# A change to a kernel

A Trainium2 kernel in raw Bass. Each change is traced through the code before it is run; then its result is given, and at the end why.

## The inputs

From the reference program:

~~~python
kernel_name = 'mk_vit_tower_postln_d2_tok_img512_r4_1fc5e0'
~~~

The reference program's inputs, by name, type and shape:

~~~text
x: float32 [32, 3, 96, 96]
L0_tok_W_main: float32 [64, 768]
L0_tok_b_main: float32 [64]
L0_tok_W_sx: float32 [16, 768]
L0_tok_b_sx: float32 [16]
L0_tok_W_sy: float32 [16, 768]
L0_tok_b_sy: float32 [16]
L0_tok_ln_g: float32 [128]
L0_tok_ln_b: float32 [128]
L0_attn_ke_w1: float32 [128, 128]
L0_attn_ke_b1: float32 [128]
L0_attn_ke_w2: float32 [128, 64]
L0_attn_ke_b2: float32 [64]
L0_attn_qe_w1: float32 [128, 128]
L0_attn_qe_b1: float32 [128]
L0_attn_qe_w2: float32 [128, 64]
L0_attn_qe_b2: float32 [64]
L0_attn_amp_w: float32 [128, 64]
L0_attn_amp_b: float32 [64]
L0_attn_v_w: float32 [128, 128]
L0_attn_v_b: float32 [128]
L0_attn_ln_g: float32 [128]
L0_attn_ln_b: float32 [128]
L0_attn_out_w: float32 [128, 128]
L0_attn_out_b: float32 [128]
L0_ffn_gamma: float32 [128]
L0_ffn_beta: float32 [128]
L0_ffn_Wd: float32 [64, 128, 128]
L0_ffn_spline_bases: float32 [64, 128, 16]
L0_ffn_spline_slopes: float32 [64, 128, 16]
L0_ffn_Wu: float32 [64, 128, 128]
L0_ffn_scale: float32 [64]
L1_attn_W_qkvb: float32 [1544, 128]
L1_attn_W_o: float32 [128, 512]
L1_attn_ln_g: float32 [128]
L1_attn_ln_b: float32 [128]
L1_ffn_gate_w: float32 [8, 128]
L1_ffn_w1: float32 [8, 512, 128]
L1_ffn_w2: float32 [8, 128, 512]
L1_ffn_w3: float32 [8, 512, 128]
L1_ffn_sw1: float32 [512, 128]
L1_ffn_sw2: float32 [128, 512]
~~~

## The kernel

This version passes the check below. Parts that the changes do not touch are left out, as marked.

~~~python
from contextlib import ExitStack
import concourse.bass as bass
from concourse import mybir
from concourse.alu_op_type import AluOpType as ALU
F32 = mybir.dt.float32
BF16 = mybir.dt.bfloat16
I32 = mybir.dt.int32
U8 = mybir.dt.uint8
ACT = mybir.ActivationFunctionType
X = mybir.AxisListType.X
D = 128
NIMG, NPATCH = 32, 36
TI = 11
PI = 3 * NPATCH
NI = TI * PI
NT = 9
N = NT * 128
# ... lines 18 to 23 left out
NH, HD = 8, 64
TURNS = 3 * HD + 1
INNER = 512
NOV = NT - 1
GRP = 4
# ... lines 29 to 35 stand in the diff
COLS = ["tok_bias", "ke_b1", "qe_b1", "ke_b2", "qe_b2", "amp_b", "ln_g", "ln_b", "gamma", "beta"]
def places():
    at, o = {}, 0
    for n, w in CONST:
# ... lines 40 to 42 left out
CAT, NCONST = places()
def vit_kernel(nc, A, out, stop=99, dbg=None):
    with ExitStack() as ctx:
        def sb(name, shape, dt=F32):
            return ctx.enter_context(nc.sbuf_tensor(name, shape, dt))
        cst = sb("cst", [128, NCONST])
        C = {n: cst[:, a:b] for n, (a, b) in CAT.items()}
# ... lines 50 to 59 left out
        regW = sb("regW", [128, 2 * E0 * 128])
        wd, wu = regW[:, 0:E0 * 128], regW[:, E0 * 128:]
        W1 = E1 * INNER
        w1, w3, w2 = regW[:, 0:W1], regW[:, W1:2 * W1], regW[:, 2 * W1:3 * W1]
# ... lines 64 to 67 left out
        w_heads = regW[:, 4608:4608 + 2 * NH * TURNS].rearrange("p (s x) -> p s x", x=TURNS)
        vbw = sb("vbw", [128, 512 + NH])
# ... lines 70 to 72 left out
        ball = sb("ball", [128, 4 * NI + 2 * (N + 128)])
        B = [ball[:, i * NI:(i + 1) * NI] for i in range(4)]
        B += [ball[:, 4 * NI + i * (N + 128):4 * NI + (i + 1) * (N + 128)] for i in range(2)]
# ... lines 76 to 90 left out
        key = sb("key", [128, NT, E0])
# ... lines 92 to 94 left out
        rk = sb("rk", [128, NT, E0])
# ... lines 96 to 108 left out
        def by_head(t):
            return t.rearrange("p (h e) -> p h e", h=NH)
        featT = regA[:, 0:6 * 2 * 12 * 65].rearrange("p (r s c x) -> p r s c x", r=6, s=2, x=65)
        xT = regW[:, 8192:8192 + N]
# ... lines 113 to 132 stand in the diff
        sg = regA[:, 4608:5632].rearrange("p (u i) -> p u i", u=2)
        gg = regA[:, 5632:6656].rearrange("p (u i) -> p u i", u=2)
        ov1 = regW[:, 13312:16384].rearrange("p (u w i) -> p u w i", u=2, w=3)
# ... lines 136 to 141 left out
        unperm = [regW[:, k * N:(k + 1) * N] for k in range(4)] + [fifth[:]]
        unperm += [B[i][:, 0:N] for i in (1, 2, 0, 5)]
        ps = ctx.enter_context(nc.psum_tensor("ps", [128, 4096], F32))
        def bank(b, n=512, p=128):
            return ps[0:p, b * 512:b * 512 + n]
        S = {}
# ... lines 148 to 153 left out
             "retr_ready", "h1_ready", "z1_ready", "tab_rest", "y_final", "sig_ready", "key_ps")
        sems("parts_high", "parts_rest", "parts_mid", "parts_low", "oh_ready", "rank_ps", "cnt_ready", "start_ps", "route_cols", "rows_ps", "pair_cols", "late_ps", "slots_ready", "pairs_ps", "pairs_ready",
             "perm_made", "perm_used", "unperm_made", "unsort_ps", "unsort_used", "tile_var", "tile_rstd", "hb_ready", "twice_ready", "sorted_ready", "win_ps", "upper_ps", "win_copied", "upper_copied", "upper_ready", "merged", "u_ready", "cell_ready", "first_cells", "ov0_ready", "yT_ps",
# ... lines 157 to 163 stand in the diff
        block = ctx.enter_context(nc.Block())
        count = {}
# ... lines 166 to 178 left out
        def done(eng, ins, name):
            post(ins, name)
            eng.wait_ge(S[name], count[name])
# ... lines 182 to 195 left out
            return job_bank(n)
        def job_bank(n):
# ... lines 198 to 205 stand in the diff
        UNITS = []
        for g in range(3):
            if g:
                UNITS += [("sum", g - 1, 1)]
            for h in range(NH):
# ... lines 211 to 213 left out
                if h == 4:
                    UNITS += [("sum", g, 0)]
# ... lines 216 to 225 stand in the diff
        NORM = {bk: NT + n + 1 for n, bk in enumerate(NORMS)}
        ACT_HALVES = {3: (0, 1), 4: (0, 1), 5: (0, 1), 6: (1,), 7: (1,), 8: (1,)}
# ... lines 228 to 234 left out
        def upto(eng, name, n):
            if n > 0:
                eng.wait_ge(S[name], n)
# ... lines 238 to 241 left out
        def _(sp):
            def load(dst, src, name):
                sp.dma_start(dst, src).then_inc(S[name], 16)
# ... lines 245 to 256 left out
            load(scale_row[:], A["scale"].partition_broadcast(128), "in_const")
# ... lines 258 to 262 left out
            sp.wait_ge(S["tok_ps"], 6)
            load(tab[0:E0, :], A["tab"], "in_tab")
            load(tab[E0:128, :], A["tab"], "in_tab")
            if stop > 3:
                for dst, n in ((sw1, "sw1"), (sw2, "sw2")):
                    load(dst, A[n], "in_ffn")
                sp.wait_ge(S["win_copied"], (HG + LG) * GRP)
# ... lines 270 to 278 stand in the diff
            if stop < 5:
                for n, v in (("in_wd", 16), ("in_wu", 16), ("in_att", 16), ("in_tab", 32), ("in_qkv", 48)):
                    sp.wait_ge(S[n], v)
            if stop == 1:
                sp.wait_ge(S["h0_ready"], 3)
                sp.dma_start(dbg[0:PI, :], HA[0:PI, :, :].rearrange("p a b -> p (a b)")).then_inc(S["stored"], 16)
            elif stop == 2:
                wait_used(sp, JOB["h1B", 2])
                sp.dma_start(dbg[:, 0:N], HB[:, 0:NT, :].rearrange("p a b -> p (a b)")).then_inc(S["stored"], 16)
            elif stop == 3:
                sp.wait_ge(S["h2_ready"], NT)
                sp.dma_start(dbg[:, 0:N], HA[:, 0:NT, :].rearrange("p a b -> p (a b)")).then_inc(S["stored"], 16)
            elif stop == 4:
                sp.wait_ge(S["h3_ready"], NT)
                sp.dma_start(dbg[:, 0:N], HB[:, 0:NT, :].rearrange("p a b -> p (a b)")).then_inc(S["stored"], 16)
            else:
                sp.wait_ge(S["y_final"], NT)
                sp.dma_start(out, HA[:, 0:NT, :]).then_inc(S["stored"], 16)
            sp.wait_ge(S["stored"], 16)
        @block.tensor
        def _(pe):
            I = C["ident"]
# ... lines 301 to 308 left out
            def job(what, g):
# ... lines 310 to 313 left out
                elif n >= 6:
                    pe.wait_ge(S["tok_used"], 3)
                elif n >= 2:
                    pe.wait_ge(S["tok_used"], 2)
                return job_bank(n)
            def tiles_T(what, g, src, p, groups, w):
                a, b = groups[g]
                o = job(what, g)
                for t in range(a, b):
                    last = nc.tensor.transpose(ps[:, o + (t - a) * w:o + (t - a) * w + w], src[0:p, t, :], I[0:p, 0:p])
# ... lines 324 to 438 left out
            def position_rows(o):
                for j in range(NT):
                    last = nc.tensor.matmul(ps[:, o + j * 128:o + (j + 1) * 128], pos[:, j:j + 1].to_broadcast([128, 128]),
                                            I, start=True, stop=True)
# ... lines 443 to 473 left out
                        nc.tensor.matmul(ps[0:NOV, o:o + E], late.to_broadcast([E, NOV]), C["triI"][0:E, 0:E], start=True, stop=True)
# ... lines 475 to 580 left out
            def tokens_T(g):
# ... lines 582 to 585 left out
                for t in range(a, b):
                    o = XT_BANK[g] * 512 + (t - a) * 128
                    last = nc.tensor.transpose(ps[:, o:o + 128], HA[:, t, :], I)
                post(last, "xT_ps")
# ... lines 590 to 594 left out
            def next_unit(*what):
                n = UNIT[what]
                assert n == count.get("unit_ps", 0)
                upto(pe, "unit_used", n - 1)
                return n
            def project_features(g, h, side):
                a, b = GROUPS[g]
                n = next_unit(SIDE[side], g, h)
                if h == 0 and side == 0:
                    pe.wait_ge(S["xT_done"], g + 1)
                w = w_heads[:, side * NH + h, :]
# ... lines 606 to 608 left out
            def gram(g, h):
                k = g * NH + h
# ... lines 611 to 614 left out
                upto(pe, "gram_used", k)
# ... lines 616 to 624 left out
            def query_sums(g, half):
                n = next_unit("sum", g, half)
                pe.wait_ge(S["unit_used"], UNIT["q", g, 4 * half + 3] + 1)
                for s_ in range(2):
                    for i in range(4):
                        f = featT[:, (g * NH + 4 * half + i) % 6, s_]
                        last = nc.tensor.matmul(unit_at(n, 0, 384)[32 * i:32 * i + 32, :].rearrange("p (c t) -> p c t", t=32),
                                                f[:, 0, 32:33].to_broadcast([128, 32]), f[:, :, 33:65], start=(s_ == 0), stop=(s_ == 1))
                post(last, "unit_ps")
            def query_sums_T(g, half):
                n = UNIT["sum", g, half]
                pe.wait_ge(S["sums_copied"], 2 * g + half + 1)
                for t in range(3):
                    last = nc.tensor.transpose(unit_at(n, 1)[:, t * 128:(t + 1) * 128], sumsT[:, t * 128:(t + 1) * 128], I)
                last.then_inc(S["sums_ps"], 1)
            def values(g, half):
                n = next_unit("v", g, half)
# ... lines 642 to 663 stand in the diff
                g = GROUP[b]
                pe.wait_ge(S["delta_done"], b + 1)
                pe.wait_ge(S["scores_ready"], g + 1)
                if b == 0:
                    pe.wait_ge(S["beta_done"], 1)
                elif b < 4:
                    pe.wait_ge(S["ot_done"], b)
# ... lines 671 to 676 stand in the diff
                    o = O_BANK[b][h // 4] * 512 + h % 4 * 65
                    for p in BLOCKS:
                        last = nc.tensor.matmul(ps[p, o:o + 65], causal[g % 2][p, (b - GROUPS[g][0]) * NH + h, :],
                                                delta[PLACE[b]][p, h, :], start=True, stop=True)
                    if h % 4 == 3:
                        last.then_inc(S["o_ps"], 1)
            def outputs_T(b):
                pe.wait_ge(S["o_done"], 2 * (b + 1) - scaled_by_act(b))
                upto(pe, "o_scaled", scaled_by_act(b))
                for i in range(4):
                    o = O_BANK[b][0] * 512 + i * 128
                    last = nc.tensor.transpose(ps[:, o:o + 128], outs[PLACE[b]][:, i * 128:(i + 1) * 128], I)
                last.then_inc(S["ot_ps"], 1)
            def project(b):
                o = O_BANK[b][1] * 512
                pe.wait_ge(S["ot_done"], b + 1)
                nc.tensor.matmul(ps[:, o:o + 128], I, HA[:, b, :], start=True, stop=False)
                for i in range(4):
                    last = nc.tensor.matmul(ps[:, o:o + 128], outT[PLACE[b]][:, i * 128:(i + 1) * 128],
# ... lines 696 to 698 left out
            def ffn_tokens_T(n):
                a, b = FIRST6[n]
                pe.wait_ge(S["h3_ready"], b)
                for t in range(a, b):
                    last = nc.tensor.transpose(ps[:, 2560 + (t - a) * 128:2560 + (t - a + 1) * 128], HB[:, t, :], I)
# ... lines 704 to 713 left out
            def shared_up(count_):
                for _ in range(count_):
# ... lines 716 to 722 left out
                        pe.wait_ge(S["sh_early_done"], 1 if n == 9 else 2)
                    o = shared_bank(n) * 512
# ... lines 725 to 740 stand in the diff
                    if g and h == 0:
                        query_sums(g - 1, 1)
                    project_features(g, h, 0)
                    if g and h == 0:
                        gram(g - 1, NH - 1)
# ... lines 746 to 751 left out
                    if g == 0 and h == 2:
                        pe.wait_ge(S["xT_done"], 3)
                        for t in range(NT):
                            last = mm(XT_BANK[1] * 512 + t * NH, xT[:, t * 128:(t + 1) * 128], w_beta, NH)
# ... lines 756 to 769 left out
                    if g == 0 and h == 1:
                        tokens_T(2)
# ... lines 772 to 786 stand in the diff
            project(3)
            outputs_T(4)
# ... lines 789 to 798 stand in the diff
            project(6)
            outputs_T(7)
            project(7)
            outputs_T(8)
# ... lines 803 to 866 left out
        def _(act):
# ... lines 868 to 917 left out
            nc.scalar.activation(tab_hi, tab, ACT.Copy).then_inc(S["tab_high"], 1)
# ... lines 919 to 932 left out
            for g, (a, b) in enumerate(TILES9):
                o = wait_full(act, "z1T", g)
                post(nc.scalar.activation(sgT[:, a * 128:b * 128], ps[:, o:o + (b - a) * 128], ACT.Sign,
                                          scale=Cc["gamma"], bias=Cc["beta"]), "job_act")
            def part_copies(r, src, between=lambda: None):
                act.wait_ge(S["z1_ready" if r == 0 else "h3_ready"], 3 if r == 0 else NT)
                flat = src[:, 0:NT, :].rearrange("p t d -> p (t d)")
                nc.scalar.activation(parts[0], flat, ACT.Copy).then_inc(S["parts_high"], 1)
                between()
                act.wait_ge(S["parts_rest"], r + 1)
                nc.scalar.activation(parts[1], rest, ACT.Copy).then_inc(S["parts_mid"], 1)
            part_copies(0, HA)
            for k in range(8):
# ... lines 946 to 948 left out
                nc.scalar.activation(tab_lo[:, c], tab[:, c], ACT.Copy).then_inc(S["tab_low"], 1)
# ... lines 950 to 952 left out
            def copy_windows(p):
                for g in range(HG + LG):
# ... lines 955 to 960 left out
                    for i in range(GRP):
                        o = (g % 2) * 512 + i * 128
                        ins = nc.scalar.activation(B[5][:, bass.ds(at[i], 128)], ps[:, o:o + 128], ACT.Copy)
                        done(act, ins, "win_copied")
            def rows_out(r):
                act.wait_ge(S["yT_ps"], r + 1)
                post(nc.scalar.activation(B[4][:, 0:N], ps[:, 1536:1536 + N], ACT.Copy), "accs_copied")
            act.wait_ge(S["perm_used"], NT)
            act.wait_ge(S["pairs_ready"], 1)
            post(nc.scalar.activation(B[4][:, 0:N].rearrange("p (g n) -> p g n", g=3),
                                      ps[:, 1536:3072].rearrange("p (g n) -> p g n", g=3)[:, :, 0:384], ACT.Identity,
                                      scale=Cc["gamma"], bias=Cc["beta"]), "sorted_ready")
            copy_windows(0)
            done(act, nc.scalar.activation(B[5][:, 0:N], B[5][:, 0:N], ACT.Sigmoid), "hn_ready")
            post(nc.scalar.activation(B[2][:, 0:N], B[5][:, 0:N], ACT.Copy, scale=float(GRID)), "u_ready")
            for c in range(3):
                act.wait_ge(S["tab_ps"], c + 1)
                o = c * 1024
                post(nc.scalar.activation(picked[:, :, c * 384:(c + 1) * 384],
                                          ps[:, o:o + 1024].rearrange("p (v n) -> p v n", v=2)[:, :, 0:384], ACT.Copy), "first_cells")
            act.wait_ge(S["cell_ready"], 1)
            for g in range(1, GRID):
                if g >= 3:
                    act.wait_ge(S["tab_used"], 3 * (g - 2))
                post(nc.scalar.activation(masks[:, g % 2, :], B[1][:, 0:N], ACT.Relu, bias=C["from_cell"][:, g:g + 1]), "mask_ready")
# ... lines 986 to 988 left out
            post(nc.scalar.activation(HB[:, 0:NT, :], HB[:, 0:NT, :], ACT.Copy, scale=2.0), "twice_ready")
            act.wait_ge(S["in_heads"], 16)
            for c in (slice(0, 2), slice(HD, HD + 1)):
                nc.scalar.activation(w_heads[:, :, c], w_heads[:, :, c], ACT.Copy, scale=-1.0).then_inc(S["edges_ready"], 1)
            if stop == 3:
                return
            def relu_parts(g, h, side):
                n, k = UNIT[SIDE[side], g, h], g * 2 * NH + 2 * h + side
# ... lines 997 to 1000 left out
                nc.scalar.activation(halves[:, k % 2, 1, :], unit_at(n, 0, 384), ACT.Relu, scale=-1.0).then_inc(S["relu_done"], 1)
            def copy_gram(g, h):
                k = g * NH + h
                act.wait_ge(S["gram_ps"], k + 1)
                if h == 0:
# ... lines 1006 to 1016 stand in the diff
                d = delta[PLACE[b]]
                nc.scalar.activation(d[:, :, 64], hscs[:, b, 1, :], ACT.Copy)
                nc.scalar.activation(d[:, :, 0:64], by_head(bank(E_BANK[b])), ACT.Copy).then_inc(S["delta_done"], 1)
            def scale_outputs(b):
                upto(act, "ot_ps", b if b < 4 else b - 2)
                for h in ACT_HALVES[b]:
                    act.wait_ge(S["o_recip"], scaled_by_act(b - 1) + ACT_HALVES[b].index(h) + 1)
                    for i in range(4):
                        o = O_BANK[b][h] * 512 + i * 65
                        last = nc.scalar.activation(by_head(outs[PLACE[b]])[:, 4 * h + i, :], ps[:, o:o + 64], ACT.Copy,
                                                    scale=hscs[:, b, 5, 4 * h + i:4 * h + i + 1])
                    last.then_inc(S["o_scaled"], 1)
            def outputs_T(b):
                act.wait_ge(S["ot_ps"], b + 1)
                upto(act, "y_ps", b if b < 4 else b - 2)
                nc.scalar.activation(outT[PLACE[b]], bank(O_BANK[b][0]), ACT.Copy).then_inc(S["ot_done"], 1)
            def tokens_T(g):
                a, b = GROUPS[g]
                act.wait_ge(S["xT_ps"], g + 1)
                post(nc.scalar.activation(xT[:, a * 128:b * 128], ps[:, XT_BANK[g] * 512:XT_BANK[g] * 512 + 384], ACT.Copy), "xT_done")
            def ffn_tokens_T(n):
                a, b = FIRST6[n]
                act.wait_ge(S["h3T_ps"], n + 1)
                post(nc.scalar.activation(h3T[:, a * 128:b * 128], ps[:, 2560:2560 + (b - a) * 128], ACT.Copy), "h3T_ready")
# ... lines 1041 to 1046 left out
            for g in range(3):
                for h in range(NH):
                    if g and h == 0:
                        copy_sums(g - 1, 1)
# ... lines 1051 to 1056 stand in the diff
                        act.wait_ge(S["beta_ps"], 1)
                        nc.scalar.activation(beta[:], bank(XT_BANK[1], NT * NH).rearrange("p (t h) -> p t h", h=NH),
                                             ACT.Sigmoid).then_inc(S["beta_done"], 1)
# ... lines 1060 to 1062 left out
                    if h == 4:
                        copy_sums(g, 0)
                    if g == 0 and h == 1:
# ... lines 1066 to 1089 stand in the diff
            scale_outputs(7)
            outputs_T(6)
            scale_outputs(8)
            outputs_T(7)
            outputs_T(8)
# ... lines 1095 to 1098 left out
            def early_shared(n):
                a, b, o = ((0, 4, 3072), (4, 6, 3840))[n]
                act.wait_ge(S["sh_early_ps"], n + 1)
                post(nc.scalar.activation(sh_early[:, a * 128:b * 128], ps[:, o:o + (b - a) * 128], ACT.Copy), "sh_early_done")
# ... lines 1103 to 1108 left out
            post(nc.scalar.activation(B[4][:, 0:N].rearrange("p (g n) -> p g n", g=3),
                                      ps[:, 1536:3072].rearrange("p (g n) -> p g n", g=3)[:, :, 0:384], ACT.Copy), "sorted_ready")
# ... lines 1111 to 1118 left out
            def result(k):
# ... lines 1120 to 1124 left out
                post(nc.scalar.activation(B[5][:, bass.ds(starts[k % 4], 128)], ps[:, 2048 + (k % 2) * 512:2176 + (k % 2) * 512],
                                          ACT.Copy), "y1_copied")
            def late_down(k):
                if k == E1:
                    places[:] = late_weights(act, 0, NOV, (E1 - 1) * INNER)
                post(nc.scalar.activation(ov1[:, k % 2, 2, :], w2[:, bass.ds(places[k - E1], INNER)], ACT.Copy), "ov_down_ready")
# ... lines 1131 to 1141 left out
        def _(pool):
            done(pool, nc.gpsimd.memset(mhalf[:], -0.5), "pool_step")
# ... lines 1144 to 1174 left out
                for i in range(NT):
                    tile_inv_sqrt(n0 + i + 1, i)
            pool.wait_ge(S["accs_copied"], 1)
# ... lines 1178 to 1183 stand in the diff
                    nc.gpsimd.tensor_tensor(HA[:, b, :], HA[:, b, :], R["l1_b"], ALU.add).then_inc(S["hb_ready"], 1)
                tile_inv_sqrt(NORM[b, k], b)
# ... lines 1186 to 1192 left out
        def _(dve):
            def step(ins):
                done(dve, ins, "dve_step")
# ... lines 1196 to 1204 left out
            def norm_scaled(src, dst, p, a, b, n):
                dve.wait_ge(S["rstd_ready"], n)
                for i in range(a, b):
                    last = nc.vector.tensor_scalar(dst[0:p, i, :], src[0:p, i, :], mv[0:p, i, 0:1], rstd[0:p, i:i + 1],
                                                   ALU.subtract, ALU.mult)
# ... lines 1210 to 1214 left out
            def over_tiles(row, p, t):
                return row[0:p, :].unsqueeze(1).to_broadcast([p, t, 128])
            def shifted_channels(g):
                a, b = TILES4[g]
                dve.wait_ge(S["tok_own"], g + 1)
                own = B[1][:, a * PI:b * PI]
                far = ps[:, (2 * g + 1) * 512:(2 * g + 1) * 512 + (b - a) * PI]
                for q in range(4):
                    p = slice(32 * q, 32 * q + 16)
                    if q < 2:
                        x, y = own[p].rearrange("p (m j) -> p m j", j=6), far[p].rearrange("p (m j) -> p m j", j=6)
                    else:
                        x, y = own[p].rearrange("p (b i) -> p b i", i=36), far[p].rearrange("p (b i) -> p b i", i=36)
# ... lines 1228 to 1282 left out
            nc.vector.tensor_copy(trib[:], C["triS"]).then_inc(S["consts_made"], 1)
# ... lines 1284 to 1441 left out
            def unsort_and_norm(r, n0, name, between=lambda i: None):
                for i in range(NT):
                    dve.wait_ge(S["unsort_ps"], r * NT + i + 1)
# ... lines 1445 to 1481 left out
            for g in range(1, GRID):
                m = masks[:, g % 2, :]
                dve.wait_ge(S["mask_ready"], g)
                for c in range(3):
# ... lines 1486 to 1491 left out
                    post(nc.vector.copy_predicated(dst, m[:, c * 384:(c + 1) * 384].unsqueeze(1).to_broadcast([128, 2, 384]), src), "tab_used")
                    n += 1
            dve.wait_ge(S["tab_used"], n)
            step(nc.vector.tensor_tensor(lp, lp, picked[:, 1, :], ALU.mult))
            done(dve, nc.vector.tensor_tensor(lp, picked[:, 0, :], lp, ALU.subtract), "hs_ready")
# ... lines 1497 to 1499 left out
            def product(g, h, side, low):
                n, r = UNIT[SIDE[side], g, h], g * NH + h
# ... lines 1502 to 1507 left out
                ins = nc.vector.scalar_tensor_tensor(featT[:, r % 6, low, :, 0 if side else 33:32 if side else 65],
                                                     unit_at(n, 1, 384).rearrange("p (c t) -> p c t", t=32), 0.0,
                                                     halves[:, k % 2, low, :].rearrange("p (c t) -> p c t", t=32),
                                                     ALU.min if low else ALU.max, ALU.mult)
# ... lines 1512 to 1520 left out
            def own(ins):
                own_steps[0] += 1
                ins.then_inc(S["l1_step"], 1)
                dve.wait_ge(S["l1_step"], own_steps[0])
            def query_sums(g, half):
                n = UNIT["sum", g, half]
                a, b = GROUPS[g]
                dve.wait_ge(S["sums_ps"], 2 * g + half + 1)
                post(nc.vector.tensor_scalar(hscs[:, a:b, 3, 4 * half:4 * half + 4],
                                             unit_at(n, 1, 384).rearrange("p (t i x) -> p t i x", t=3, i=4)[:, :, :, 0], 8.0 * EPS, None,
                                             ALU.mult), "unit_used")
            def group_scales(g):
                a, b = GROUPS[g]
                dve.wait_ge(S["gram_used"], NH * (g + 1))
                own(nc.vector.reciprocal(hscs[:, a:b, 1, :], graw[g % 2][:, :, :, 32]))
                if g == 0:
                    dve.wait_ge(S["beta_done"], 1)
                own(nc.vector.tensor_tensor(hscs[:, a:b, 0, :], hscs[:, a:b, 1, :], beta[:, a:b, :], ALU.mult))
                own(nc.vector.tensor_tensor(hscs[:, a:b, 2, :], hscs[:, a:b, 1, :], hscs[:, a:b, 0, :], ALU.mult))
            def scaled_values(g, half):
                n = UNIT["v", g, half]
                dve.wait_ge(S["unit_ps"], n + 1)
                for i, t in enumerate(range(2 * half, min(2 * half + 2, 3))):
# ... lines 1544 to 1550 stand in the diff
                r = graw[g % 2]
                gk = gk4[:, 0:768].rearrange("p (t h x) -> p t h x", t=3, h=NH)
                own(nc.vector.tensor_tensor(gk, r[:, :, :, 0:32], hscs[:, a:b, 2, :].unsqueeze(3).to_broadcast([128, 3, NH, 32]), ALU.mult))
                gk = gk4[:, 0:768].rearrange("p (q x) -> p q x", x=32)
                own(nc.vector.tensor_tensor(gk, gk, C["maskU"].unsqueeze(1).to_broadcast([128, 24, 32]), ALU.mult))
            def causal_scores(g):
                if g >= 2:
                    dve.wait_ge(S["o_ps"], 2 * GROUPS[g - 2][1])
                nc.vector.tensor_tensor(causal[g % 2].rearrange("p (t h) x -> p t h x", t=3), graw[g % 2][:, :, :, 33:65],
                                        C["maskT"].unsqueeze(1).unsqueeze(1).to_broadcast([128, 3, NH, 32]),
                                        ALU.mult).then_inc(S["scores_ready"], 1)
            def to_lanes(g):
# ... lines 1563 to 1579 stand in the diff
                    dve.wait_ge(S["o_ps"], 2 * b + h + 1)
                    if h == 0:
                        upto(dve, "ot_ps", b if b < 4 else b - 2)
                    o = bank(O_BANK[b][h], 260).rearrange("p (h e) -> p h e", h=4)
                    hs_ = slice(4 * h, 4 * h + 4)
                    own(nc.vector.scalar_tensor_tensor(hsc[:, 4, hs_], o[:, :, 64], 8.0, hsc[:, 3, hs_], ALU.mult, ALU.add))
                    if h in ACT_HALVES.get(b, ()):
                        nc.vector.reciprocal(hsc[:, 5, hs_], hsc[:, 4, hs_]).then_inc(S["o_recip"], 1)
                        continue
                    own(nc.vector.reciprocal(hsc[:, 5, hs_], hsc[:, 4, hs_]))
                    nc.vector.tensor_tensor(by_head(outs[PLACE[b]])[:, hs_, :], o[:, :, 0:64],
                                            hsc[:, 5, hs_].unsqueeze(2).to_broadcast([128, 4, 64]), ALU.mult).then_inc(S["o_done"], 1)
            def add_projected(b):
                dve.wait_ge(S["y_ps"], b + 1)
                y = bank(O_BANK[b][1], 128)
# ... lines 1595 to 1597 left out
                done(dve, nc.vector.scalar_tensor_tensor(HB[:, b, :], y, mv[:, b, 0:1], R["l1_g"], ALU.subtract, ALU.mult), "y_done")
            def norm_affine(j):
                dve.wait_ge(S["tile_rstd"], NORM[j, 0])
                dve.wait_ge(S["hb_ready"], j + 1)
                own(nc.vector.scalar_tensor_tensor(HB[:, j, :], HB[:, j, :], rstd[:, j:j + 1], HA[:, j, :], ALU.mult, ALU.add))
                tile_stats(HB, j)
            def last_norm(b):
                post(tile_norm(HB, b, NORM[b, 1]), "h3_ready")
            own(nc.vector.memset(gk4[:], 0.0))
            for g in range(3):
                for i in range(2 * NH):
# ... lines 1609 to 1622 left out
                        decayed_gram(g - 1)
                    if g and i == 3:
                        to_lanes(g - 1)
# ... lines 1626 to 1665 stand in the diff
            norm_affine(3)
            add_projected(5)
            norm_affine(4)
            last_norm(3)
            norm_affine(5)
            outputs(6)
            last_norm(4)
            last_norm(5)
            outputs(7)
            outputs(8)
            add_projected(6)
            add_projected(7)
            norm_affine(6)
            add_projected(8)
            norm_affine(7)
            last_norm(6)
            norm_affine(8)
            last_norm(7)
            last_norm(8)
            dve.wait_ge(S["gate_ps"], 2)
            lg = key[:, :, 0:E1]
            step(nc.vector.tensor_copy(lg, ps[:, 3584:3584 + NT * E1].rearrange("p (t e) -> p t e", e=E1)))
            step(nc.vector.tensor_reduce(kmax[:], lg, X, ALU.max))
            done(dve, nc.vector.tensor_tensor(wtop[:], kmax[:], kmax[:], ALU.subtract), "top_ready")
            step(nc.vector.tensor_tensor(lg, lg, kmax[:].unsqueeze(2).to_broadcast([128, NT, E1]), ALU.is_equal))
            step(nc.vector.tensor_tensor(lg, lg, C["prefer"].unsqueeze(1).to_broadcast([128, NT, E1]), ALU.mult))
            step(nc.vector.tensor_reduce(kmax[:], lg, X, ALU.max))
            done(dve, nc.vector.tensor_tensor(oh[:, :, 0, 0:E1], lg, kmax[:].unsqueeze(2).to_broadcast([128, NT, E1]), ALU.is_equal), "oh_ready")
# ... lines 1694 to 1697 left out
            for k in range(E1 + NOV):
# ... lines 1699 to 1706 left out
                post(nc.vector.tensor_tensor(gg[:, k % 2, :], ps[:, (k % 2) * 1024 + 512:(k % 2) * 1024 + 1024], sg[:, k % 2, :],
                                             ALU.mult), "g_done")
# ... lines 1709 to 1711 left out
            step(nc.vector.tensor_tensor(scl[:], scl[:], wtop[:], ALU.mult))
# ... lines 1713 to 1716 left out
def pack(a):
# ... lines 1718 to 1751 left out
    o["scale"] = a["L0_ffn_scale"]
# ... lines 1753 to 1758 left out
    w = a["L1_attn_W_qkvb"].reshape(NH, 3 * HD + 1, 128)
    q = np.arange(HD)
    turns = np.concatenate([np.roll(q, 2), np.roll(q, 1), q[-1:], q])
    o["qkw"] = np.concatenate([w[:, i * HD + turns].reshape(NH * TURNS, 128) for i in range(2)], axis=0).T
    o["vbw"] = np.concatenate([w[:, 2 * HD:3 * HD].reshape(NH * HD, 128), w[:, 3 * HD]], axis=0).T
# ... lines 1764 to 1769 left out
    o["sw2"] = a["L1_ffn_sw2"].reshape(128, 4, 128).transpose(2, 1, 0).reshape(128, -1)
    c = {}
# ... lines 1772 to 1778 stand in the diff
    c["slot"] = np.broadcast_to(np.arange(N), (128, N))
    c["tile_end"] = np.broadcast_to(np.arange(1, 9) * 128, (128, 8))
# ... lines 1781 to 1792 left out
    o["consts"] = np.concatenate([np.asarray(c[n], f) for n, _ in CONST], axis=1)
# ... lines 1794 to 1805 left out
~~~

## The check

Each version is built for the chip and then run in the instruction-level simulator with its race detector on. The run must end, and the outputs must be finite and agree with the reference within bounds. A version can fail by a data race, a semaphore race, a deadlock, NaN or inf, wrong values, a read of memory that it has not written, or a refusal by the build. The simulator fills memory that was never written with NaN and refuses most reads of bytes that still belong to an earlier tile.

## Change 1, to the kernel above

~~~diff
--- before.py
+++ after.py
@@ -29,7 +29,7 @@
 TILES4 = [(0, 4), (4, 8), (8, 11)]
 FIRST_CHUNKS = [(0, 1), (1, 2), (2, 4), (4, 6)]
 TILES9 = [(0, 4), (4, 8), (8, 9)]
-CONST = [("ident", 128), ("maskimg", PI), ("maskU", 32), ("maskT", 32), ("triS", 128), ("triI", 128),
+CONST = [("ident", 128), ("maskimg", PI), ("maskU", 32), ("minus_first", 1), ("maskT", 32), ("triS", 128), ("triI", 128),
          ("slot", N), ("tile_end", 8), ("expert1", E0), ("invnorm", 1), ("sin_scale", 1), ("sin_bias", 1), ("kcol", 1), ("k128", 1),
          ("slotcol", NT), ("keybias", E0), ("prefer", E1), ("one", 1), ("from_cell", GRID)]
 ROWS = ["tok_g", "tok_b", "v_b", "out_b", "l1_g", "l1_b"]
@@ -113,20 +113,24 @@
         halves = regW[:, 9344:10880].rearrange("p (n s x) -> p n s x", n=2, s=2)
         graw = [regW[:, a:a + 1560].rearrange("p (t h x) -> p t h x", h=NH, x=65) for a in (10880, 12440)]
         solved = regW[:, 14000:15024]
-        inverse_T = solved.rearrange("p (q t) -> p q t", t=32)
+        lower_left = [regW[:, a:a + 768].rearrange("p (t h x) -> p t h x", h=NH, x=32) for a in (0, 768)]
+        firsts = [by_head(ball[:, a:a + 512]) for a in (3088, 3600)]
+        crossed = [by_head(ball[:, a:a + 512]) for a in (4112, 4624)]
+        inverse_T = ball[:, 5136:5904].rearrange("p (q t) -> p q t", t=32)
         causal = [ball[:, a:a + 768].rearrange("p (q t) -> p q t", t=32) for a in (0, 768)]
         sumsT = regW[:, 15536:15920]
         homes = [attw[:, 0:512], tokw[:, 1024:1536], sgT[:, 0:1024].bitcast(F32), ohs[:, 0:1024].bitcast(F32),
                  ball[:, 6144:6656], ball[:, 6656:7168]]
         rhs_v = [by_head(t) for t in homes]
-        gk4, lower = sb("gk4", [128, NH * 128]), sb("lower", [128, NH * 128])
+        gk4, lower = sb("gk4", [128, NH * 128]), sb("lower", [128, 2 * 528])
         ov_wd, ov_wu = gk4, lower
-        lower3 = lower.rearrange("p (s t) -> p s t", t=32)
+        lower3 = lower[:, 0:1024].rearrange("p (s t) -> p s t", t=32)
+        pair16 = lower.rearrange("p (c x) -> p c x", c=2)[:, :, 0:512].rearrange("p c (s t) -> p c s t", t=32)
         term = k64.rearrange("p a b -> p (a b)")
         PLACE = [0, 0, 0, 0, 1, 2, 0, 1, 2]
-        delta = [by_head(t) for t in (rk.rearrange("p a b -> p (a b)")[:, 0:NH * 65], regW[:, 12440:12960], regW[:, 12960:13480])]
+        delta = [by_head(t) for t in (rk.rearrange("p a b -> p (a b)")[:, 0:NH * 65], ball[:, 1536:2056], ball[:, 2056:2576])]
         outs = [regW[:, 15024:15536], regW[:, 9344:9856], regW[:, 9856:10368]]
-        outT = [key.rearrange("p a b -> p (a b)")[:, 0:512], regW[:, 10368:10880], regW[:, 13480:13992]]
+        outT = [key.rearrange("p a b -> p (a b)")[:, 0:512], regW[:, 10368:10880], ball[:, 2576:3088]]
         hscs = sb("hscs", [128, NT, 6, NH])
         beta = sb("beta", [128, NT, NH])
         gs = regA[:, 0:4 * N]
@@ -157,7 +161,7 @@
              "accs_copied", "hn_ready", "posrow_ready")
         sems("tab_split", "tab_high", "tab_low", "tab_ps", "tab_used", "mask_ready", "hs_ready", "h2_ready")
         sems("edges_ready", "unit_ps", "unit_used", "relu_done", "signs_set", "gram_ps", "gram_used", "sums_copied", "sums_ps", "beta_ps", "beta_done",
-             "xT_ps", "xT_done", "scores_ready", "solved", "e_ps", "delta_done",
+             "xT_ps", "xT_done", "scores_ready", "solved", "half_zero", "half_ready", "inverse_ready", "first_ps", "first_done", "cross_ps", "cross_done", "e_ps", "delta_done",
              "o_ps", "o_done", "o_recip", "o_scaled", "ot_ps", "ot_done", "y_ps", "y_done", "l1_step")
         sems("h3_ready", "h3T_ready", "gate_ps", "s1_ps", "s1_used", "sh_ps", "sh_early_ps", "sh_early_done", "sh_added", "up_ps", "silu_done", "g_done",
              "y1_ps", "y1_copied", "ov_up_ready", "ov_down_ready", "h3T_ps", "top_ready", "wtop_exp")
@@ -198,8 +202,8 @@
             return ((n + 6) % 8) * 512
         UNIT_BANKS = [(5, 6), (0, 1)]
         G_BANK = 2
-        E_BANK = [7, 7, 7, 7, 0, 7, 3, 1, 0]
-        O_BANK = [(3, 4), (3, 4), (3, 4), (3, 4), (1, 2), (0, 7), (4, 3), (2, 1), (7, 0)]
+        E_BANK = [7, 7, 7, 7, 0, 5, 3, 1, 6]
+        O_BANK = [(3, 4), (3, 4), (3, 4), (3, 4), (1, 2), (6, 7), (0, 4), (5, 2), (3, 7)]
         BLOCKS = [slice(32 * i, 32 * i + 32) for i in range(4)]
         GROUPS = [(0, 3), (3, 6), (6, 9)]
         GROUP = [g for g, (a, b) in enumerate(GROUPS) for _ in range(a, b)]
@@ -216,10 +220,8 @@
         UNITS += [("sum", 2, 1), ("v", 2, 0), ("v", 2, 1)]
         UNIT = {u: n for n, u in enumerate(UNITS)}
         SIDE = ("q", "k")
-        STEPS = [{3: (1, 3), 4: (3, 6), 5: (6, 9), 6: (9, 11), 7: (11, 13), 8: (13, 15), 9: (15, 17), 10: (17, 19), 11: (19, 21),
-                  12: (21, 23), 13: (23, 25), 14: (25, 28), 15: (28, 31)},
-                 {3: (1, 3), 4: (3, 7), 5: (7, 8), 6: (8, 11), 7: (11, 14), 8: (14, 15), 9: (15, 16), 10: (16, 17), 11: (17, 20),
-                  12: (20, 23), 13: (23, 25), 14: (25, 27), 15: (27, 31)}]
+        STEPS = {3: (1, 3)}
+        STEPS.update({i: (i - 1, i) for i in range(4, 16)})
         FIRST6 = ((0, 6), (6, 9))
         NORMS = [(0, 0), (0, 1), (1, 0), (1, 1), (2, 0), (2, 1), (3, 0), (4, 0), (3, 1), (5, 0), (4, 1), (5, 1),
                  (6, 0), (7, 0), (6, 1), (8, 0), (7, 1), (8, 1)]
@@ -270,9 +272,8 @@
                 sp.wait_ge(S["upper_copied"], HG * GRP)
                 sp.wait_ge(S["ov0_ready"], 1)
                 load(w_heads, A["qkw"], "in_heads")
-                sp.wait_ge(S["unsort_ps"], NT)
+                sp.wait_ge(S["e_ps"], NT)
                 load(w1, A["w1"], "in_ffn2")
-                sp.wait_ge(S["e_ps"], NT)
                 load(w3, A["w3"], "in_ffn2")
                 sp.wait_ge(S["y_ps"], NT)
                 load(w2, A["w2"], "in_ffn2")
@@ -642,22 +643,48 @@
                 for i, t in enumerate(range(GROUPS[g][0] + 2 * half, min(GROUPS[g][0] + 2 * half + 2, GROUPS[g][1]))):
                     last = nc.tensor.matmul(unit_at(n, i), xT[:, t * 128:(t + 1) * 128], w_v, start=True, stop=True)
                 post(last, "unit_ps")
-            def solve_all(b):
+            def solve_firsts(b):
                 g = GROUP[b]
-                pe.wait_ge(S["solved"], g + 1)
+                pe.wait_ge(S["inverse_ready"], g + 1)
                 pe.wait_ge(S["unit_used"], UNIT["v", g, (b - GROUPS[g][0]) // 2] + 1)
                 if b == 0:
                     pe.wait_ge(S["xT_done"], 3)
-                if b == 4:
+                elif b < 4:
+                    pe.wait_ge(S["delta_done"], b)
+                elif b < 6:
                     pe.wait_ge(S["unit_used"], len(UNITS))
-                elif b >= 6:
+                else:
                     pe.wait_ge(S["ot_done"], b - 2)
-                else:
-                    upto(pe, "delta_done", min(b, 4))
                 for h in range(NH):
                     o = E_BANK[b] * 512 + h * 64
                     for p in BLOCKS:
                         last = nc.tensor.matmul(ps[p, o:o + 64], inverse_T[p, (b - GROUPS[g][0]) * NH + h, :], rhs_v[b % 6][p, h, :],
+                                                start=True, stop=True)
+                last.then_inc(S["first_ps"], 1)
+            def cross(b):
+                g = GROUP[b]
+                pe.wait_ge(S["first_done"], b + 1)
+                if b == 0:
+                    pe.wait_ge(S["xT_done"], 3)
+                elif b < 4:
+                    pe.wait_ge(S["ot_done"], b)
+                elif b >= 6:
+                    pe.wait_ge(S["delta_done"], b - 1)
+                pe.wait_ge(S["half_ready"], g + 1)
+                nc.tensor.matmul(bank(O_BANK[b][0]), I, homes[b % 6], start=True, stop=False)
+                for h in range(NH):
+                    o = O_BANK[b][0] * 512 + h * 64
+                    for p in BLOCKS:
+                        last = nc.tensor.matmul(ps[p, o:o + 64], lower_left[g % 2][p, b - GROUPS[g][0], h, :], firsts[b % 2][p, h, :],
+                                                start=False, stop=True)
+                last.then_inc(S["cross_ps"], 1)
+            def solve_seconds(b):
+                g = GROUP[b]
+                pe.wait_ge(S["cross_done"], b + 1)
+                for h in range(NH):
+                    o = E_BANK[b] * 512 + h * 64
+                    for p in BLOCKS:
+                        last = nc.tensor.matmul(ps[p, o:o + 64], inverse_T[p, (b - GROUPS[g][0]) * NH + h, :], crossed[b % 2][p, h, :],
                                                 start=True, stop=True)
                 last.then_inc(S["e_ps"], 1)
             def outputs(b):
@@ -671,6 +698,8 @@
                     pe.wait_ge(S["y_done"], b)
                 elif b == 4:
                     pe.wait_ge(S["gram_used"], 3 * NH)
+                elif b == 5:
+                    pe.wait_ge(S["delta_done"], 4)
                 elif b >= 6:
                     pe.wait_ge(S["y_done"], b - 2)
                 for h in range(NH):
@@ -725,16 +754,11 @@
                     post(nc.tensor.matmul(ps[:, o:o + 384], sw1[:, c * 128:(c + 1) * 128], h3T[:, g * 384:(g + 1) * 384],
                                           start=True, stop=True), "s1_ps")
             def output_step(g, i):
-                c, k = divmod(i - 3, 5)
+                c, k = divmod(i - 1, 5)
                 if g == 2 and c >= 0:
                     if k == 0 and c:
                         project(c - 1)
-                    if k == 0:
-                        solve_all(c)
-                    elif k == 2:
-                        outputs(c)
-                    elif k == 4:
-                        outputs_T(c)
+                    (solve_firsts, cross, solve_seconds, outputs, outputs_T)[k](c)
             pe.wait_ge(S["edges_ready"], 2)
             for g in range(3):
                 for h in range(NH):
@@ -772,15 +796,20 @@
                     output_step(g, 2 * h + 1)
             query_sums(2, 1)
             gram(2, NH - 1)
-            outputs_T(2)
             query_sums_T(2, 1)
             values(2, 0)
             project(2)
             values(2, 1)
-            solve_all(3)
-            solve_all(4)
+            solve_firsts(3)
+            solve_firsts(4)
+            cross(3)
+            solve_firsts(5)
+            cross(4)
+            solve_seconds(3)
+            cross(5)
+            solve_seconds(4)
             outputs(3)
-            solve_all(5)
+            solve_seconds(5)
             outputs(4)
             outputs_T(3)
             outputs(5)
@@ -789,10 +818,16 @@
             project(4)
             outputs_T(5)
             project(5)
-            solve_all(6)
-            solve_all(7)
+            solve_firsts(6)
+            solve_firsts(7)
+            cross(6)
+            solve_firsts(8)
+            cross(7)
+            solve_seconds(6)
+            cross(8)
+            solve_seconds(7)
             outputs(6)
-            solve_all(8)
+            solve_seconds(8)
             outputs(7)
             outputs_T(6)
             outputs(8)
@@ -1006,11 +1041,25 @@
                     upto(act, "scores_ready", g - 1)
                 nc.scalar.activation(graw[g % 2][:, :, h, :], bank(G_BANK, 195).rearrange("p (t x) -> p t x", x=65),
                                      ACT.Copy).then_inc(S["gram_used"], 1)
+            def copy_lower_left(g):
+                if g == 0:
+                    act.wait_ge(S["half_zero"], 1)
+                if g >= 2:
+                    act.wait_ge(S["cross_ps"], GROUPS[g - 2][1])
+                nc.scalar.activation(lower_left[g % 2][:, :, :, 16:32], graw[g % 2][:, :, :, 16:32], ACT.Copy).then_inc(S["half_ready"], 1)
             def copy_sums(g, half):
                 n = UNIT["sum", g, half]
                 act.wait_ge(S["unit_ps"], n + 1)
                 upto(act, "sums_ps", 2 * g + half)
                 nc.scalar.activation(sumsT[:], unit_at(n, 0, 384), ACT.Copy).then_inc(S["sums_copied"], 1)
+            def copy_firsts(b):
+                act.wait_ge(S["first_ps"], b + 1)
+                upto(act, "cross_ps", b - 1)
+                nc.scalar.activation(firsts[b % 2], by_head(bank(E_BANK[b])), ACT.Copy, scale=C["minus_first"]).then_inc(S["first_done"], 1)
+            def copy_crossed(b):
+                act.wait_ge(S["cross_ps"], b + 1)
+                upto(act, "e_ps", b - 1)
+                nc.scalar.activation(crossed[b % 2], by_head(bank(O_BANK[b][0])), ACT.Copy).then_inc(S["cross_done"], 1)
             def delta_of(b):
                 act.wait_ge(S["e_ps"], b + 1)
                 upto(act, "o_ps", 2 * b if b < 4 else 2 * (b - 2))
@@ -1051,6 +1100,7 @@
                     relu_parts(g, h, 0)
                     if g and h == 0:
                         copy_gram(g - 1, NH - 1)
+                        copy_lower_left(g - 1)
                     if g == 0 and h == 1:
                         tokens_T(1)
                     if g == 0 and h == 2:
@@ -1066,24 +1116,34 @@
                         tokens_T(2)
                     if g == 2:
                         for i in (2 * h, 2 * h + 1):
-                            c, k = divmod(i - 3, 5)
-                            if c >= 0 and k == 0:
-                                delta_of(c)
-                            elif c >= 0 and k == 4:
-                                outputs_T(c)
+                            c, k = divmod(i - 1, 5)
+                            if c >= 0 and k != 3:
+                                (copy_firsts, copy_crossed, delta_of, None, outputs_T)[k](c)
             copy_sums(2, 1)
             copy_gram(2, NH - 1)
-            outputs_T(2)
+            copy_lower_left(2)
+            copy_firsts(3)
+            copy_firsts(4)
+            copy_crossed(3)
+            copy_firsts(5)
+            copy_crossed(4)
             delta_of(3)
+            copy_crossed(5)
             delta_of(4)
+            scale_outputs(3)
             delta_of(5)
-            scale_outputs(3)
             outputs_T(3)
             scale_outputs(4)
             outputs_T(4)
             scale_outputs(5)
             outputs_T(5)
+            copy_firsts(6)
+            copy_firsts(7)
+            copy_crossed(6)
+            copy_firsts(8)
+            copy_crossed(7)
             delta_of(6)
+            copy_crossed(8)
             delta_of(7)
             scale_outputs(6)
             delta_of(8)
@@ -1178,6 +1238,8 @@
             for s_, sign in ((0, 1.0), (1, -1.0)):
                 nc.gpsimd.memset(featT[:, :, s_, :, 32], sign).then_inc(S["signs_set"], 1)
             unsort(0)
+            pool.wait_ge(S["unsort_ps"], NT)
+            nc.gpsimd.memset(regW[:, 0:1536], 0.0).then_inc(S["half_zero"], 1)
             for b, k in NORMS:
                 if k == 0:
                     pool.wait_ge(S["y_ps"], b + 1)
@@ -1544,7 +1606,7 @@
                     b = GROUPS[g][0] + t
                     upto(dve, "e_ps", b - 5)
                     last = nc.vector.tensor_tensor(rhs_v[b % 6], unit_at(n, i).rearrange("p (h e) -> p h e", h=NH),
-                                                   hscs[:, b, 0, :].unsqueeze(2).to_broadcast([128, NH, 64]), ALU.mult)
+                                                   graw[g % 2][:, t, :, 32:33].to_broadcast([128, NH, 64]), ALU.mult)
                 post(last, "unit_used")
             def decayed_gram(g):
                 a, b = GROUPS[g]
@@ -1563,17 +1625,22 @@
                 own(nc.vector.transpose(lower3, gk4.rearrange("p (q t) -> p t q", t=32)))
             def solve_rows(a, b):
                 for j in range(a, b):
-                    n, rest_ = 31 - j, lower3[:, 0:j, j + 1:32]
-                    t = term[:, 0:n * j].rearrange("p (s t) -> p s t", t=n)
+                    n, rest_ = 15 - j, pair16[:, :, 0:j, j + 1:16]
+                    t = term[:, 0:2 * n * j].rearrange("p (c s t) -> p c s t", c=2, t=n)
                     if n:
-                        own(nc.vector.tensor_tensor(t, lower3[:, 0:j, j:j + 1].to_broadcast([128, j, n]),
-                                                    lower3[:, j:j + 1, j + 1:32].to_broadcast([128, j, n]), ALU.mult))
+                        own(nc.vector.tensor_tensor(t, pair16[:, :, 0:j, j:j + 1].to_broadcast([128, 2, j, n]),
+                                                    pair16[:, :, j:j + 1, j + 1:16].to_broadcast([128, 2, j, n]), ALU.mult))
                         own(nc.vector.tensor_tensor(rest_, rest_, t, ALU.add))
             def from_lanes(g):
                 own(nc.vector.memset(lower[:, 0:1024:33], 1.0))
+                done(dve, nc.vector.transpose(solved.rearrange("p (q t) -> p t q", t=32), lower3.rearrange("p s t -> p t s")), "solved")
+                a, b = GROUPS[g]
                 if g:
                     dve.wait_ge(S["e_ps"], GROUPS[g - 1][1])
-                nc.vector.transpose(solved.rearrange("p (q t) -> p t q", t=32), lower3.rearrange("p s t -> p t s")).then_inc(S["solved"], 1)
+                nc.vector.tensor_tensor(inverse_T.rearrange("p (t h) x -> p t h x", h=NH),
+                                        solved[:, 0:768].rearrange("p (t h x) -> p t h x", h=NH, x=32),
+                                        hscs[:, a:b, 2, :].unsqueeze(3).to_broadcast([128, 3, NH, 32]),
+                                        ALU.mult).then_inc(S["inverse_ready"], 1)
             def outputs(b):
                 hsc = hscs[:, b]
                 for h in range(2):
@@ -1626,40 +1693,39 @@
                     if g and i == 4:
                         causal_scores(g - 1)
                     if g and i >= 3:
-                        solve_rows(*STEPS[g - 1][i])
-                    c, k = divmod(i - 3, 5)
+                        solve_rows(*STEPS[i])
+                    c, k = divmod(i - 1, 5)
                     if g == 2 and c >= 0:
-                        if k == 2:
+                        if k == 3:
                             outputs(c)
-                            if c:
-                                last_norm(c - 1)
                         if c and k == 0:
                             add_projected(c - 1)
                         if c and k == 1:
                             norm_affine(c - 1)
+                        if c and k == 2:
+                            last_norm(c - 1)
                 if g:
                     from_lanes(g - 1)
             query_sums(2, 1)
             group_scales(2)
             decayed_gram(2)
             to_lanes(2)
-            solve_rows(1, 5)
             scaled_values(2, 0)
             scaled_values(2, 1)
-            solve_rows(5, 7)
+            solve_rows(1, 3)
             add_projected(2)
             causal_scores(2)
+            solve_rows(3, 4)
+            norm_affine(2)
+            solve_rows(4, 7)
+            last_norm(2)
             solve_rows(7, 9)
-            norm_affine(2)
-            solve_rows(9, 13)
-            last_norm(2)
+            outputs(3)
+            solve_rows(9, 11)
+            outputs(4)
+            solve_rows(11, 13)
+            outputs(5)
             solve_rows(13, 15)
-            outputs(3)
-            solve_rows(15, 21)
-            outputs(4)
-            solve_rows(21, 27)
-            outputs(5)
-            solve_rows(27, 31)
             from_lanes(2)
             add_projected(3)
             add_projected(4)
@@ -1772,7 +1838,8 @@
     i, j = np.arange(128)[:, None], np.arange(128)[None, :]
     c["ident"] = i == j
     c["maskimg"] = ((i // NPATCH == j // NPATCH) & (i <= j) & (i < PI))[:, :PI]
-    c["maskU"] = -1.0 * (j[:, :32] < i % 32)
+    c["maskU"] = -1.0 * ((j[:, :32] < i % 32) & (j[:, :32] // 16 == i % 32 // 16))
+    c["minus_first"] = -1.0 * (i % 32 < 16)
     c["maskT"] = i % 32 <= j[:, :32]
     c["triS"] = i < j
     c["triI"] = i <= j
~~~

### Trace

1. The diff, in order.
 - `CONST`/`COLS` constants: a one-column `minus_first` is added to `cst`.
 - Buffers: `lower_left` is regW 0:1536, `firsts` is ball 3088:4112, `crossed` is ball 4112:5136, `inverse_T` is ball 5136:5904. `lower` grows to 1056 columns, with view `pair16`. `delta[1..2]` and `outT[2]` move to ball 1536:3088.
 - Semaphores: half_zero, half_ready, inverse_ready, first_ps/done, cross_ps/done.
 - Banks: `E_BANK`, `O_BANK` for b = 5 to 8.
 - `STEPS` becomes one table, j up to 14.
 - SP: the `w1` load now waits `e_ps` NT.
 - PE: `solve_all` splits into `solve_firsts`, `cross`, `solve_seconds`, with a new schedule.
 - ACT: `copy_lower_left`, `copy_firsts`, `copy_crossed`.
 - Pool: a memset of regW 0:1536 after `unsort_ps` NT.
 - DVE: `rhs_v` scaled by graw column 32, half-size `solve_rows`, `from_lanes` with an extra scaled copy, a new schedule.
 - Host: `maskU`, `minus_first`.

2. Algebra. Before, the system is (I + D2 S) d = D0 v, with D0 = r*beta (`hscs` 0), D2 = r*r*beta (`hscs` 2) and r = 1/graw[..32]. Now u = v*graw[..32] = v/r, and `inverse_T` is scaled by `hscs[.., 2, ..]` per partition, which is the source token, so it applies inv*D2. D2*u = D0*v. `maskU` keeps only strict lower parts inside each 16-half, so the inverse is block diagonal. `firsts` is -d on p%32 < 16 and 0 elsewhere. `cross` gives u + lower_left^T firsts, and its columns 0:16 are zero, so the first half stays u and the second becomes u - S d1. The second solve gives both halves. Values agree.

3. `pair16` addressing. With c = 1 the base is 528 = 16*32 + 16, i.e. row 16, column 16 of the 32x32 lane layout. The slice ends at 528 + 512 = 1040, within 1056. Trips: i = 3 runs j = 1, 2; i = 8 runs j = 7 (n = 8, term 2*8*7 = 112 columns); i = 15 runs j = 14 (n = 1). j = 15 would have n = 0. In the tail, (1,3),(3,4),(4,7),(7,9),(9,11),(11,13),(13,15) covers 1 to 14. `own` waits after each instruction. Growth is 128 bytes for `lower` and 4 bytes for `cst`. `ov_wu = lower` is also 1056 wide now; its uses are in left-out lines.

4. Zeros for `lower_left`. Does the memset hit live `unperm` tiles (regW k*1152)? Pool waits `unsort_ps` NT, the count on which the old `w1` load relied. ACT waits `half_zero` before `half_ready`, and `cross` waits `half_ready` g+1, so the zeros reach PE in order. SP's `w1` waits `e_ps` 9, posted by `solve_seconds(8)` after `cross(8)`. Closed.

5. Who writes what `copy_lower_left` reads? It reads `graw[g % 2][:, :, :, 16:32]` for all eight heads. The writer is `copy_gram`, on ACT too: `nc.scalar.activation(graw[g % 2][:, :, h, :], ...).then_inc(S["gram_used"], 1)`. At g = 1, h = 0 ACT issues `copy_gram(0, 7)`, whose increment takes `gram_used` to 8, and next `copy_lower_left(0)`. Its waits are `half_zero` >= 1 alone, which Pool posts without waiting for `copy_gram(0, 7)`. Its read covers head 7, columns 16:32, which the instruction in front is still writing.

6. Does something else order it? At g = 2, h = 0, `copy_gram(1, 7)` is followed by `copy_lower_left(1)`, and neither `g == 0` nor `g >= 2` holds, so there is no wait at all. At the tail, `copy_lower_left(2)` waits `cross_ps` >= 3; that is `cross(2)`, which needs only group 0's data and says nothing about `gram_used` 24. No `gram_used` wait stands on ACT in any of these places. DVE waits it in `group_scales`, but ACT does not wait on DVE there.

7. Could queue order on ACT be enough? The Trainium skill's VectorE page measures that a consecutive same-engine read-after-write with no semaphore reads stale, naming the ScalarE accumulator output used as the next op's scale as well, and says AWS's compiler treats such a pair as needing a semaphore. The printed kernel follows this: `done(act, ins, "win_copied")` before the Sigmoid over `B[5]`, `done(..., "hn_ready")` before the copy to `B[2]`, and `own`/`step` on DVE. The new `from_lanes` also uses `done(dve, ..., "solved")` before reading `solved`. `copy_lower_left` has no counterpart. The access pair is unordered.

8. Is `rhs_v`'s new read of `graw` ordered? DVE waits `gram_used` 8(g+1) in `group_scales`, which also writes the scales for this group. A refill of the same `graw` half waits `scores_ready`, posted by a DVE instruction after `scaled_values` in the printed tail; for groups 0 and 1 the call site is left out.

9. Banks and ring waits. `firsts[b % 2]` is rewritten after `cross_ps` b-1, `crossed[b % 2]` after `e_ps` b-1, and `inverse_T` after `e_ps` of the previous group. `solve_firsts(8)` writes bank 6, formerly `O_BANK[5][0]`, and waits `ot_done` 6, posted by the copy of outputs 5. `solve_firsts(5)` in bank 5 waits `unit_used` for all units. In `cross`, the `start=True` identity matmul clears the bank's `has_written` bits and writes every column, and all later ones are `start=False`, as the PSUM page asks.

10. Deadlock at group 2: `output_step` i = 1 runs `solve_firsts(0)`, needing `inverse_ready` 1, posted at the end of DVE's g = 1. ACT serves `copy_firsts(0)` at i = 1, `copy_crossed(0)` at 2, `delta_of(0)` at 3 and `outputs_T(0)` at 5; DVE serves `outputs(0)` at i = 4. i = 15 ends with `outputs_T(2)`, matching the removed tail calls on both engines. In the tail, PE order 3, 4, cross 3, 5, cross 4, seconds 3 matches ACT's. No cycle appears.

11. Weighing. The algebra, the ring waits and the schedule hold in what is printed. The unordered pair `copy_gram(0, 7)` then `copy_lower_left(0)` exists on every schedule, and is met at g = 1, h = 0, before any of the new solves run. A race detector that follows semaphores should report ACT reading `graw` (regW 10880 onward) against ACT's own unfinished write. The remaining doubt is whether the detector orders adjacent ACT instructions by itself, and the unseen uses of `ov_wu`. The forecast is a data race.

Verdict before the run: it fails with a data race (chance of passing: 12 in 100).

### Result

The version failed with a data race.

~~~text
RaceCondition: Single-core race (core 0)
READ(regW) without proper synchronization with prior op WRITE(regW) which is Activation instruction #219, but this READ is only synchronized with Activation instructions through #215.
Prior Instruction I-6291 : ACT Activation wait:S[gram_ps]>=8 out=[dt.float32@regW_set+11335:[[16384, 128], [520, 3], [1, 65]]] in=[dt.float32@ps_set+1024:[[4096, 128], [1, 195]], 0, 1, 0] func=ActivationFunctionType.Copy  update:S[gram_used]++1
Current Instruction I-6293 : ACT Activation wait:S[half_zero]>=1 out=[dt.float32@regW_set+16:[[16384, 128], [32, 24], [1, 16]]] in=[dt.float32@regW_set+10896:[[16384, 128], [65, 24], [1, 16]], 0, 1, 0] func=ActivationFunctionType.Copy  update:S[half_ready]++1
~~~

## Why change 1 failed

Another version passed the same check. Against the failing version:

~~~diff
--- before.py
+++ after.py
@@ -676,7 +676,7 @@
                     o = O_BANK[b][0] * 512 + h * 64
                     for p in BLOCKS:
                         last = nc.tensor.matmul(ps[p, o:o + 64], lower_left[g % 2][p, b - GROUPS[g][0], h, :], firsts[b % 2][p, h, :],
-                                                start=False, stop=True)
+                                                start=False, stop=(h == NH - 1))
                 last.then_inc(S["cross_ps"], 1)
             def solve_seconds(b):
                 g = GROUP[b]
@@ -1042,6 +1042,7 @@
                 nc.scalar.activation(graw[g % 2][:, :, h, :], bank(G_BANK, 195).rearrange("p (t x) -> p t x", x=65),
                                      ACT.Copy).then_inc(S["gram_used"], 1)
             def copy_lower_left(g):
+                act.wait_ge(S["gram_used"], NH * (g + 1))
                 if g == 0:
                     act.wait_ge(S["half_zero"], 1)
                 if g >= 2:
@@ -1100,6 +1101,7 @@
                     relu_parts(g, h, 0)
                     if g and h == 0:
                         copy_gram(g - 1, NH - 1)
+                    if g and h == 1:
                         copy_lower_left(g - 1)
                     if g == 0 and h == 1:
                         tokens_T(1)
~~~

`copy_gram(0, 7)` writes the last head of `graw[0]`. The offset 11335 is 10880 + 7*65, over 3 tiles of 65 columns, and its update is `gram_used`. The next ACT compute instruction is the new `copy_lower_left(0)`. It reads 24 runs of 16 from 10896 = 10880 + 16, head 7 among them, and waits only `half_zero` >= 1, which Pool posts.

No wait proves that the write has landed. The message sees this read ordered behind Activation instructions through #215, while the write is #219. The deciding rule comes from the message and from the kernel's own `done` habit: off TensorE, a same-engine read after write needs a wait that proves the writer's completion, or an explicit drain.

`act.wait_ge(S["gram_used"], NH * (g + 1))` cures it: 8, 16 and 24 for the three groups. Moving the call to h == 1 adds no `gram_used` wait on ACT by itself, and it leaves the tail call for group 2 where it was. The changed `stop` flag in `cross` is on PE and touches neither instruction of the reported pair. The earlier kernel had no such ACT read of `graw`.

Chip harm is unclear. The Trainium skill's VectorE page measures stale same-engine reads for DVE pairs and for a ScalarE accumulator used as `scale`, and says AWS's compiler wants a semaphore. A plain ScalarE copy that reads a preceding copy's output is not among those measurements, and this read reaches head 7 of the last-written tile only at its own end.

The trace in hindsight. The forecast was right. Steps 5 to 7 decided it, and the reported pair is the one named in step 5.

One slip in step 1: "`CONST`/`COLS` constants". The diff changes `CONST` only and leaves `COLS` as it was. The offsets, banks, ring counts and step ranges of the other steps recount correctly.

Step 3 left the uses of `ov_wu` open and step 8 the `scaled_values` call for groups 0 and 1, both on left-out lines; the passing version keeps these parts and meets no objection in the simulator. The doubt in step 11 whether the detector orders adjacent ACT instructions is settled: it does not. No second fault was named.

To carry over. To carry over: off TensorE, when a change adds an instruction that reads a buffer its own engine has just filled, look for a wait that proves the last writer's completion, or an explicit drain; the queue position does not supply it, nor does a wait on another engine's semaphore unless that increment follows a wait for the write.
